# A change to a kernel

A Trainium2 kernel in Tile for eight cores. Each change is traced through the code before it is run; then its result is given, and at the end why.

## The inputs

From the reference program:

~~~python
kernel_name = 'mk_xattn_ffn_d1_seqx_r8_8a40aa'
~~~

The reference program's inputs, by name, type and shape, before any split over the cores:

~~~text
x: bfloat16 [4, 256, 128]
ctx_768: bfloat16 [4, 256, 96]
L0_xattn_q_w: bfloat16 [128, 128]
L0_xattn_q_b: bfloat16 [128]
L0_xattn_kv_w: bfloat16 [96, 256]
L0_xattn_kv_b: bfloat16 [256]
L0_xattn_proj_w: bfloat16 [128, 128]
L0_xattn_proj_b: bfloat16 [128]
L0_ffn_ln1_w: bfloat16 [128]
L0_ffn_ln2_w: bfloat16 [128]
L0_ffn_Wq: bfloat16 [128, 128]
L0_ffn_bq: bfloat16 [128]
L0_ffn_Wk: bfloat16 [128, 32]
L0_ffn_bk: bfloat16 [32]
L0_ffn_Wv: bfloat16 [128, 32]
L0_ffn_bv: bfloat16 [32]
L0_ffn_qn_w: bfloat16 [8]
L0_ffn_kn_w: bfloat16 [8]
L0_ffn_Wg: bfloat16 [8, 8]
L0_ffn_bg: bfloat16 [8]
L0_ffn_Wo: bfloat16 [128, 128]
L0_ffn_bo: bfloat16 [128]
L0_ffn_Wr: bfloat16 [128, 8]
L0_ffn_br: bfloat16 [8]
L0_ffn_W1: bfloat16 [8, 128, 512]
L0_ffn_b1: bfloat16 [8, 512]
L0_ffn_W2: bfloat16 [8, 256, 128]
L0_ffn_b2: bfloat16 [8, 128]
~~~

## The kernel

This version passes the check below. Lines that stand in the diff are not repeated here, as marked.

~~~python
# ... lines 1 to 4 stand in the diff
F32 = mybir.dt.float32
BF = mybir.dt.bfloat16
HF = mybir.dt.float16
U32 = mybir.dt.uint32
AF = mybir.ActivationFunctionType
OP = mybir.AluOpType
AX = mybir.AxisListType
NEG = -1.0e30
SC = 8.0 ** -0.5
def input_shard_spec():
    ab = ("core_a", "core_b")
    return {"x": (ab, "hbm", None), "ctx_768": (ab, None, None)}
def _core_table():
    inv = 1.0 / 10000.0 ** (np.arange(0, 8, 2, dtype=np.float32) / 8)
    t = np.arange(256, dtype=np.float32)
    f = t[:, None] * inv[None, :].astype(np.float32)
    c, s = np.cos(f), np.sin(f)
    tab = np.zeros((8, 128, 20), np.float32)
    for r in range(8):
        h = r % 2
        cc, ss = c[h * 128:(h + 1) * 128], s[h * 128:(h + 1) * 128]
        tab[r, :, 0:4] = cc
# ... lines 27 to 310 stand in the diff
        nc.vector.tensor_copy(oT2[:], p_oT2[:])
        p_wg = PS([128, 9], F32, "p_wg")
        nc.tensor.matmul(p_wg[:], e8[:], wg[:], start=True, stop=True)
        wgb = T([128, 16, 8], HF, "wgb")
        nc.vector.tensor_tensor(wgb[:], blk.rearrange("p (h d) -> p h d", d=8), p_wg[:, 0:8].unsqueeze(1).to_broadcast([128, 16, 8]), OP.mult)
        bgh = T([128, 1], F32, "bgh")
        nc.vector.tensor_scalar(bgh[:], p_wg[:, 8:9], 0.5, None, OP.mult)
        wof = T([128, 128], BF, "wof")
        nc.gpsimd.tensor_scalar(wof[:], wo[:], 0.5, None, OP.mult)
        p_g = PS([128, 128], F32, "p_g")
        nc.tensor.matmul(p_g[:], wgb[:].rearrange("p h d -> p (h d)"), oT2[:], start=True, stop=True)
        th = T([128, 128], F32, "th")
        nc.scalar.activation(th[:], p_g[:], AF.Tanh, scale=0.5, bias=bgh[:])
# ... lines 324 to 347 stand in the diff
        nc.vector.scalar_tensor_tensor(lg[:], p_lg[:], r3[:], brB[:], OP.mult, OP.add)
        mx = T([128, 8], F32, "mx")
        nc.vector.max(mx[:], lg[:])
        ix = T([128, 8], U32, "ix")
# ... lines 352 to 379 stand in the diff
            nc.tensor.matmul(p_u[:], hm[:, e, :], w1[:, e, :], start=False, stop=(e == 7))
        t2 = T([128, 256], F32, "t2")
        nc.scalar.activation(t2[:], p_u[:, 256:512], AF.Tanh, scale=0.5)
        act = T([128, 256], BF, "act")
        nc.vector.scalar_tensor_tensor(act[:], t2[:], 1.0, p_u[:, 0:256], OP.add, OP.mult)
        am = T([128, 2, 8, 128], BF, "am")
# ... lines 386 to 398 stand in the diff
        res = T([128, 128], BF, "res")
        nc.vector.tensor_tensor(res[:], p_y[:], xs[:], OP.add)
        fin = T([128, 8, 128], BF, "fin")
        with tc.collective(replica_groups=[list(range(8))], shared_outs=[fin[:]], sems=1) as cc:
            (recv,) = cc.sems
            inc = cc.remote_dma_broadcast_einops(fin[:], res[:], remote_sem=recv, repeat="R p f -> S p R f")
            cc.wait_inc(recv, inc, acquire=[fin[:]])
        nc.sync.dma_start(out=out[:, :, :].rearrange("b (h p) c -> p (b h) c", p=128), in_=fin[:])
~~~

## The check

Each version is built for the chip and then run in the instruction-level simulator with its race detector on. The run must end, and the outputs must be finite and agree with the reference within bounds. A version can fail by a data race, a semaphore race, a deadlock, NaN or inf, wrong values, a read of memory that it has not written, or a refusal by the build. The simulator fills memory that was never written with NaN and refuses most reads of bytes that still belong to an earlier tile. Tile gives a tile its slot at its first write; tiles of one tag take their slots in the order in which the code first writes them, while other ready work may be reordered; a deadlock over slots is found when the kernel is built.

## Change 1, to the kernel above

~~~diff
--- before.py
+++ after.py
@@ -1,4 +1,3 @@
-import math
 import numpy as np
 import concourse.bass as bass
 from concourse import mybir
@@ -27,284 +26,303 @@
         tab[r, :, 4:8] = cc
         tab[r, :, 8:12] = -ss
         tab[r, :, 12:16] = ss
-        tab[r, :, 16] = 0.0 if h else NEG
+        tab[r, :, 16] = float(h)
     return tab.reshape(8 * 128, 20)
-def _const_pack():
+def _small_pack():
     p = np.arange(128)
-    ident = np.eye(128, dtype=np.float32)
+    jm = ((p[:, None] // 8) % 4 == np.arange(4)[None, :]).astype(np.float32)
+    iota = np.tile(np.arange(8, dtype=np.float32), (128, 1))
+    return np.concatenate([jm, iota], axis=1)
+def _big_pack():
+    p = np.arange(128)
     causal = np.where(p[:, None] <= p[None, :], 0.0, NEG).astype(np.float32)
     block = (p[:, None] // 8 == p[None, :] // 8).astype(np.float32)
     e8 = np.zeros((128, 128), np.float32)
     e8[:8] = (np.arange(8)[:, None] == p[None, :] % 8)
-    jm = np.zeros((128, 128), np.float32)
-    jm[:4] = ((p[None, :] // 8) % 4 == np.arange(4)[:, None])
-    iota = np.tile(np.arange(8, dtype=np.float32), (128, 1))
-    delta = np.zeros((128, 512), np.float32)
-    for j in range(4):
-        delta[j, j * 128:(j + 1) * 128] = 1.0
-    return np.concatenate([ident, causal, block, e8, jm, delta, iota], axis=1)
+    return np.concatenate([causal, block, e8], axis=1)
 def kernel(tc, ins, outs):
     nc = tc.nc
     out = outs[0]
     W = lambda k: ins["L0_xattn_" + k]
     G = lambda k: ins["L0_ffn_" + k]
     row = lambda ap: ap[:].unsqueeze(0)
-    pack_np = _const_pack()
-    pack_d = nc.inline_tensor(pack_np, name="cpack")
+    col = lambda ap: ap[:].unsqueeze(1)
+    small_d = nc.inline_tensor(_small_pack(), name="csmall")
+    big_d = nc.inline_tensor(_big_pack(), name="cbig")
     core_d = nc.inline_tensor(_core_table(), name="ctab")
     with tc.sbuf_pool(name="sb", bufs=1) as sb, tc.psum_pool(name="ps", bufs=1) as ps:
         def T(shape, dt, name):
             return sb.tile(shape, dt, name=name)
         def PS(shape, dt, name, tag="mm", bufs=3):
             return ps.tile(shape, dt, name=name, tag=tag, bufs=bufs)
-        pid = nc.sync.partition_id()
+        def PSS(name):
+            return ps.tile([128, 2, 512], F32, name=name, tag="S", bufs=2)
+        nc.scalar.preload_act_table_set("natural_log_exp_and_others")
         x_sb = T([128, 128], BF, "x_sb")
         nc.sync.dma_start(out=x_sb[:], in_=ins["x"][:, :, :].rearrange("b n c -> (b n) c"))
         ctx_sb = T([128, 2, 96], BF, "ctx_sb")
-        nc.sync.dma_start(out=ctx_sb[:], in_=ins["ctx_768"][:, :, :].rearrange("b (k p) c -> p (b k) c", p=128))
-        cp = T([128, pack_np.shape[1]], F32, "cp")
-        nc.sync.dma_start(out=cp[:], in_=pack_d[:, :])
-        wq = T([128, 128], BF, "wq")
-        nc.sync.dma_start(out=wq[:], in_=W("q_w")[:, :])
+        nc.scalar.dma_start(out=ctx_sb[:], in_=ins["ctx_768"][:, :, :].rearrange("b (k p) c -> p (b k) c", p=128))
         wkv = T([97, 256], BF, "wkv")
         nc.sync.dma_start(out=wkv[0:96, :], in_=W("kv_w")[:, :])
-        nc.sync.dma_start(out=wkv[96:97, :], in_=row(W("kv_b")))
-        qb4 = T([4, 128], BF, "qb4")
-        nc.sync.dma_start(out=qb4[:], in_=row(W("q_b")).to_broadcast([4, 128]))
+        nc.scalar.dma_start(out=wkv[96:97, :], in_=row(W("kv_b")))
+        cs = T([128, 12], F32, "cs")
+        nc.sync.dma_start(out=cs[:], in_=small_d[:, :])
+        wq = T([128, 128], BF, "wq")
+        nc.scalar.dma_start(out=wq[:], in_=W("q_w")[:, :])
+        qbc = T([128, 1], BF, "qbc")
+        nc.sync.dma_start(out=qbc[:], in_=col(W("q_b")))
+        rows = T([1, 512], BF, "rows")
+        nc.sync.dma_start(out=rows[:, 0:128], in_=row(W("proj_b")))
         wp = T([128, 128], BF, "wp")
         nc.sync.dma_start(out=wp[:], in_=W("proj_w")[:, :])
-        rows = T([1, 512], BF, "rows")
-        nc.sync.dma_start(out=rows[:, 0:128], in_=row(W("proj_b")))
-        nc.sync.dma_start(out=rows[:, 128:256], in_=row(G("ln1_w")))
-        nc.sync.dma_start(out=rows[:, 256:384], in_=row(G("bo")))
-        core = T([128, 20], F32, "core")
-        nc.sync.dma_start(out=core[:], in_=core_d[bass.ds(pid * 128, 128), :])
-        wqkv = T([128, 352], BF, "wqkv")
+        wqkv = T([128, 192], BF, "wqkv")
         nc.sync.dma_start(out=wqkv[:, 0:128], in_=G("Wq")[:, :])
         nc.sync.dma_start(out=wqkv[:, 128:160], in_=G("Wk")[:, :])
         nc.sync.dma_start(out=wqkv[:, 160:192], in_=G("Wv")[:, :])
-        bqkv = T([1, 352], BF, "bqkv")
+        ln1c = T([128, 1], BF, "ln1c")
+        nc.sync.dma_start(out=ln1c[:], in_=col(G("ln1_w")))
+        bqkv = T([1, 192], BF, "bqkv")
         nc.sync.dma_start(out=bqkv[:, 0:128], in_=row(G("bq")))
         nc.sync.dma_start(out=bqkv[:, 128:160], in_=row(G("bk")))
         nc.sync.dma_start(out=bqkv[:, 160:192], in_=row(G("bv")))
         qkn = T([128, 2, 8], BF, "qkn")
         nc.sync.dma_start(out=qkn[:, 0, :], in_=row(G("qn_w")).to_broadcast([128, 8]))
         nc.sync.dma_start(out=qkn[:, 1, :], in_=row(G("kn_w")).to_broadcast([128, 8]))
+        pid = nc.sync.partition_id()
+        core = T([128, 20], F32, "core")
+        nc.sync.dma_start(out=core[:], in_=core_d[bass.ds(pid * 128, 128), :])
+        cb = T([128, 384], F32, "cb")
+        nc.sync.dma_start(out=cb[:], in_=big_d[:, :])
         wg = T([8, 9], BF, "wg")
         nc.sync.dma_start(out=wg[:, 0:8], in_=G("Wg")[:, :])
-        nc.sync.dma_start(out=wg[:, 8:9], in_=G("bg")[:].unsqueeze(1))
+        nc.sync.dma_start(out=wg[:, 8:9], in_=col(G("bg")))
         wo = T([128, 128], BF, "wo")
         nc.sync.dma_start(out=wo[:], in_=G("Wo")[:, :])
-        ln2r = T([128, 128], BF, "ln2r")
-        nc.sync.dma_start(out=ln2r[:], in_=row(G("ln2_w")).to_broadcast([128, 128]))
+        nc.sync.dma_start(out=rows[:, 128:256], in_=row(G("bo")))
         ln2c = T([128, 1], BF, "ln2c")
-        nc.sync.dma_start(out=ln2c[:], in_=G("ln2_w")[:].unsqueeze(1))
+        nc.sync.dma_start(out=ln2c[:], in_=col(G("ln2_w")))
         wr = T([128, 8], BF, "wr")
         nc.sync.dma_start(out=wr[:], in_=G("Wr")[:, :])
         brB = T([128, 8], BF, "brB")
         nc.sync.dma_start(out=brB[:], in_=row(G("br")).to_broadcast([128, 8]))
+        w1 = T([128, 8, 512], BF, "w1")
+        nc.sync.dma_start(out=w1[:], in_=G("W1")[:, :, :].rearrange("e d f -> d e f"))
+        w2 = T([128, 2, 8, 128], BF, "w2")
+        for k in range(2):
+            nc.sync.dma_start(out=w2[:, k, :, :], in_=G("W2")[:, k * 128:(k + 1) * 128, :].rearrange("e f d -> f e d"))
         b1 = T([8, 512], BF, "b1")
         nc.sync.dma_start(out=b1[:], in_=G("b1")[:, :])
         b2 = T([8, 128], BF, "b2")
         nc.sync.dma_start(out=b2[:], in_=G("b2")[:, :])
-        w1 = T([128, 8, 512], BF, "w1")
-        nc.sync.dma_start(out=w1[:], in_=G("W1")[:, :, :].rearrange("e d f -> d e f"))
-        w2 = T([128, 2, 8, 128], BF, "w2")
-        for k in range(2):
-            nc.sync.dma_start(out=w2[:, k, :, :], in_=G("W2")[:, k * 128:(k + 1) * 128, :].rearrange("e f d -> f e d"))
-        idf = cp[:, 0:128]
-        blk = cp[:, 256:384]
-        iota8 = cp[:, 1024:1032]
         idb = T([128, 128], BF, "idb")
-        nc.vector.tensor_copy(idb[:], idf)
         idh = T([128, 128], HF, "idh")
-        nc.gpsimd.tensor_copy(idh[:], idf)
-        half = T([128, 20], F32, "half")
-        nc.gpsimd.memset(half[:], -0.5)
-        wqm = T([128, 4, 4, 4, 8], BF, "wqm")
-        nc.gpsimd.memset(wqm[:], 0.0)
-        wq_v = wq[:].rearrange("c (g j d) -> c g j d", g=4, j=4)
-        for j in range(4):
-            nc.gpsimd.tensor_copy(wqm[:, j, :, j, :], wq_v[:, :, j, :])
-        qbm = T([4, 128], BF, "qbm")
-        nc.gpsimd.tensor_tensor(qbm[:], qb4[:], cp[0:4, 512:640], OP.mult)
-        delta = T([4, 512], BF, "delta")
-        d0 = 640
-        nc.gpsimd.tensor_copy(delta[:], cp[0:4, d0:d0 + 512])
-        iota8 = cp[:, d0 + 512:d0 + 520]
-        caus = T([128, 128], BF, "caus")
-        nc.gpsimd.tensor_copy(caus[:], cp[:, 128:256])
-        e8 = T([8, 128], BF, "e8")
-        nc.gpsimd.tensor_copy(e8[:], cp[0:8, 384:512])
+        idf = T([128, 128], F32, "idf")
+        cen = T([128, 128], F32, "cen")
         ones = T([1, 128], BF, "ones")
+        onef = T([128, 128], BF, "onef")
+        nc.gpsimd.memset(onef[:], 1.0)
+        nc.gpsimd.affine_select(idb[:], onef[:], pattern=[[-1, 128]], compare_op=OP.is_equal, fill=0.0, base=0, channel_multiplier=1)
         nc.gpsimd.memset(ones[:], 1.0)
-        onesc = T([128, 128], BF, "onesc")
-        nc.gpsimd.memset(onesc[:], 1.0)
+        nc.gpsimd.tensor_copy(idh[:], idb[:])
         ctxT = T([97, 256], BF, "ctxT")
         nc.gpsimd.memset(ctxT[96:97, :], 1.0)
+        vA = T([128, 2, 16, 9], HF, "vA")
+        nc.gpsimd.memset(vA[:], 1.0)
+        half = T([128, 1], F32, "half")
+        nc.gpsimd.memset(half[:], -0.5)
+        vB = T([128, 2, 4, 9], HF, "vB")
+        nc.gpsimd.memset(vB[:], 1.0)
+        nc.gpsimd.tensor_copy(idf[:], idb[:])
+        nc.gpsimd.tensor_scalar(cen[:], idf[:], 1.0 / 128, None, OP.subtract)
+        jm = cs[:, 0:4]
+        iota8 = cs[:, 4:12]
         p_ct = PS([96, 256], BF, "p_ct")
         for k in range(2):
             nc.tensor.transpose(p_ct[:, k * 128:(k + 1) * 128], ctx_sb[:, k, :], idb[:])
-        nc.vector.tensor_copy(ctxT[0:96, :], p_ct[:])
+        nc.scalar.copy(ctxT[0:96, :], p_ct[:])
         p_k = PS([128, 256], F32, "p_k")
         nc.tensor.matmul(p_k[:], wkv[:, 0:128], ctxT[:], start=True, stop=True)
         kT = T([128, 256], HF, "kT")
         nc.scalar.copy(kT[:], p_k[:])
-        vA = T([128, 2, 16, 9], HF, "vA")
-        nc.gpsimd.memset(vA[:], 1.0)
+        kM = T([128, 4, 256], HF, "kM")
+        for j in range(4):
+            eng = nc.vector if j < 2 else nc.gpsimd
+            eng.tensor_scalar(kM[:, j, :], kT[:], jm[:, j:j + 1], None, OP.mult)
         p_v = PS([128, 2, 128], F32, "p_v")
         for k in range(2):
             nc.tensor.matmul(p_v[:, k, :], ctxT[:, k * 128:(k + 1) * 128], wkv[:, 128:256], start=True, stop=True)
-            nc.vector.tensor_copy(vA[:, k, :, 0:8], p_v[:, k, :].rearrange("p (h d) -> p h d", d=8))
-        def ln_stats(src, name):
-            st = T([128, 6], F32, name + "_st")
-            nc.vector.bn_stats(st[:], src)
-            mv = T([128, 2], F32, name + "_mv")
-            nc.vector.bn_aggr(mv[:], st[:])
-            return mv
-        def rpow(src, name, mul, add):
-            n = src.shape[1]
+        nc.vector.tensor_copy(vA[:, :, :, 0:8], p_v[:].rearrange("p k (h d) -> p k h d", d=8))
+        def rsq(src, n, name, scale, eps):
             a = T([128, n], F32, name + "_a")
-            nc.vector.tensor_scalar(a[:], src, mul, add, OP.mult, OP.add)
+            nc.scalar.activation(a[:], src, AF.Ln, scale=scale, bias=eps)
             r = T([128, n], F32, name + "_r")
-            nc.gpsimd.tensor_tensor(r[:], a[:], half[:, 0:n], OP.pow)
+            nc.scalar.activation(r[:], a[:], AF.Exp, scale=-0.5)
             return r
-        mv0 = ln_stats(x_sb[:], "ln0")
-        r0 = rpow(mv0[:, 1:2], "r0", 1.0, 1e-5)
+        epsc = T([128, 4], F32, "epsc")
+        nc.gpsimd.memset(epsc[:, 0:1], 1e-5)
+        nc.gpsimd.memset(epsc[:, 1:2], 1e-11)
+        nc.gpsimd.memset(epsc[:, 2:3], 1e-6)
+        st0 = T([128, 6], F32, "st0")
+        nc.vector.bn_stats(st0[:], x_sb[:])
+        mv0 = T([128, 2], F32, "mv0")
+        nc.vector.bn_aggr(mv0[:], st0[:])
+        r0 = rsq(mv0[:, 1:2], 1, "r0", 1.0, epsc[:, 0:1])
         xl = T([128, 128], HF, "xl")
         nc.vector.tensor_scalar(xl[:], x_sb[:], mv0[:, 0:1], r0[:], OP.subtract, OP.mult)
         p_xT = PS([128, 128], HF, "p_xT")
         nc.tensor.transpose(p_xT[:], xl[:], idh[:])
         xlT = T([128, 128], HF, "xlT")
         nc.vector.tensor_copy(xlT[:], p_xT[:])
-        p_q = PS([128, 4, 128], F32, "p_q")
-        nc.tensor.matmul(p_q[:], qbm[:], delta[:].rearrange("k (j n) -> k j n", j=4), start=True, stop=False)
-        for j in range(4):
-            nc.tensor.matmul(p_q[:, j, :], wqm[:, j].rearrange("c g j d -> c (g j d)"), xlT[:], start=False, stop=(j == 3))
-        qT = T([128, 4, 128], HF, "qT")
-        nc.vector.tensor_copy(qT[:, 0:2, :], p_q[:, 0:2, :])
-        nc.scalar.copy(qT[:, 2:4, :], p_q[:, 2:4, :])
+        p_q = PS([128, 128], F32, "p_q")
+        nc.tensor.matmul(p_q[:], wq[:], xlT[:], start=True, stop=True)
+        qT = T([128, 128], HF, "qT")
+        qbf = T([128, 1], F32, "qbf")
+        nc.gpsimd.tensor_copy(qbf[:], qbc[:])
+        nc.vector.tensor_scalar(qT[:], p_q[:], qbf[:], None, OP.add)
         P1 = T([128, 2, 16, 128], BF, "P1")
         p_o = PS([128, 16, 9], F32, "p_o", tag="o", bufs=1)
-        for g in range(4):
+        rl = T([128, 16], F32, "rl")
+        o1 = T([128, 16, 8], HF, "o1")
+        def pv(po, P, V, heads, vidx):
+            for h in heads:
+                for k in range(2):
+                    nc.tensor.matmul(po[:, h, :], P[:, k, h, :], V[:, k, vidx(h), :], start=(k == 0), stop=(k == 1))
+        def norm_heads(po, r, o, a, b):
+            nc.vector.reciprocal(r[:, a:b], po[:, a:b, 8])
+            nc.vector.tensor_tensor(o[:, a:b, :], po[:, a:b, 0:8], r[:, a:b].unsqueeze(2).to_broadcast([128, b - a, 8]), OP.mult)
+        for gp in range(2):
             for k in range(2):
-                p_s = PS([128, 4, 128], F32, f"s{g}{k}", tag="S", bufs=4)
-                nc.tensor.matmul(p_s[:], kT[32 * g:32 * g + 32, k * 128:(k + 1) * 128], qT[32 * g:32 * g + 32], start=True, stop=True)
-                nc.scalar.activation(P1[:, k, 4 * g:4 * g + 4, :], p_s[:], AF.Exp, scale=SC)
-        for h in range(16):
-            for k in range(2):
-                nc.tensor.matmul(p_o[:, h, :], P1[:, k, h, :], vA[:, k, h, :], start=(k == 0), stop=(k == 1))
-                rl = T([128, 16], F32, "rl")
-        nc.vector.reciprocal(rl[:], p_o[:, :, 8])
-        o1 = T([128, 16, 8], HF, "o1")
-        nc.vector.tensor_tensor(o1[:], p_o[:, :, 0:8], rl[:].unsqueeze(2).to_broadcast([128, 16, 8]), OP.mult)
+                p_s = PSS(f"s{gp}{k}")
+                for j in range(4):
+                    for gg in range(2):
+                        g = 2 * gp + gg
+                        sl = slice(32 * g, 32 * g + 32)
+                        nc.tensor.matmul(p_s[:, gg, j * 128:(j + 1) * 128], kM[sl, j, k * 128:(k + 1) * 128], qT[sl, :], start=True, stop=True)
+                nc.scalar.activation(P1[:, k, 8 * gp:8 * gp + 8, :].rearrange("p h n -> p (h n)"), p_s[:].rearrange("p a f -> p (a f)"), AF.Exp, scale=SC)
+            pv(p_o, P1, vA, range(8 * gp, 8 * gp + 8), lambda h: h)
+        norm_heads(p_o, rl, o1, 0, 16)
+        wl = T([128, 192], F32, "wl")
+        ln1f = T([128, 1], F32, "ln1f")
+        nc.gpsimd.tensor_copy(ln1f[:], ln1c[:])
+        nc.gpsimd.tensor_scalar(wl[:], wqkv[:], ln1f[:], None, OP.mult)
+        p_wc = PS([128, 192], F32, "p_wc")
+        nc.tensor.matmul(p_wc[:], cen[:], wl[:], start=True, stop=True)
+        wc = T([128, 192], HF, "wc")
+        nc.vector.tensor_copy(wc[:], p_wc[:])
+        p_bb = PS([128, 192], F32, "p_bb")
+        nc.tensor.matmul(p_bb[:], ones[:], bqkv[:], start=True, stop=True)
+        bB = T([128, 192], F32, "bB")
+        nc.vector.tensor_copy(bB[:], p_bb[:])
+        qkf = T([128, 2, 8], F32, "qkf")
+        nc.gpsimd.tensor_scalar(qkf[:, 0, :], qkn[:, 0, :], SC, None, OP.mult)
+        nc.gpsimd.tensor_copy(qkf[:, 1, :], qkn[:, 1, :])
+        rope = T([128, 2, 20, 8], HF, "rope")
+        for t in range(2):
+            tb = core[:, 8 * t:8 * t + 8].unsqueeze(1)
+            nc.gpsimd.tensor_tensor(rope[:, t, 0:16, :], tb.to_broadcast([128, 16, 8]), qkf[:, 0:1, :].to_broadcast([128, 16, 8]), OP.mult)
+            nc.gpsimd.tensor_tensor(rope[:, t, 16:20, :], tb.to_broadcast([128, 4, 8]), qkf[:, 1:2, :].to_broadcast([128, 4, 8]), OP.mult)
+        caus = T([128, 128], BF, "caus")
+        nc.gpsimd.tensor_copy(caus[:], cb[:, 0:128])
+        blk = cb[:, 128:256]
+        e8 = T([8, 128], BF, "e8")
+        nc.gpsimd.tensor_copy(e8[:], cb[0:8, 256:384])
         p_oT = PS([128, 128], HF, "p_oT")
         nc.tensor.transpose(p_oT[:], o1[:].rearrange("p h d -> p (h d)"), idh[:])
         oT = T([128, 128], HF, "oT")
         nc.vector.tensor_copy(oT[:], p_oT[:])
         p_x1 = PS([128, 128], F32, "p_x1")
         nc.tensor.matmul(p_x1[:], ones[:], rows[:, 0:128], start=True, stop=False)
+        nc.tensor.matmul(p_x1[:], idb[:], x_sb[:], start=False, stop=False)
         nc.tensor.matmul(p_x1[:], oT[:], wp[:], start=False, stop=True)
-        x1 = T([128, 128], F32, "x1")
-        nc.vector.tensor_tensor(x1[:], p_x1[:], x_sb[:], OP.add)
-        mv1 = ln_stats(x1[:], "ln1")
-        r1 = rpow(mv1[:, 1:2], "r1", 1.0, 1e-5)
-        r2 = rpow(mv1[:, 1:2], "r2", 1.0 + 1e-6, 1e-11)
-        hh = T([128, 128], HF, "hh")
-        nc.vector.tensor_scalar(hh[:], x1[:], mv1[:, 0:1], r2[:], OP.subtract, OP.mult)
-        z = T([128, 128], F32, "z")
-        nc.vector.tensor_scalar(z[:], x1[:], mv1[:, 0:1], r1[:], OP.subtract, OP.mult)
-        p_l1 = PS([128, 1], F32, "p_l1")
-        nc.tensor.matmul(p_l1[:], rows[:, 128:256], ones[:, 0:1], start=True, stop=True)
-        ln1c = T([128, 1], F32, "ln1c")
-        nc.vector.tensor_copy(ln1c[:], p_l1[:])
-        p_hT = PS([128, 128], HF, "p_hT")
-        nc.tensor.transpose(p_hT[:], hh[:], idh[:])
-        hT = T([128, 128], HF, "hT")
-        nc.vector.tensor_scalar(hT[:], p_hT[:], ln1c[:], None, OP.mult)
-        sw_o = wqkv[:, 192:352].rearrange("c (h t d) -> c h t d", t=2, d=4)
-        sw_i = wqkv[:, 0:160].rearrange("c (h t d) -> c h t d", t=2, d=4)
-        bs_o = bqkv[:, 192:352].rearrange("c (h t d) -> c h t d", t=2, d=4)
-        bs_i = bqkv[:, 0:160].rearrange("c (h t d) -> c h t d", t=2, d=4)
-        for t in range(2):
-            nc.gpsimd.tensor_copy(sw_o[:, :, t, :], sw_i[:, :, 1 - t, :])
-            nc.gpsimd.tensor_copy(bs_o[:, :, t, :], bs_i[:, :, 1 - t, :])
-        qkf = T([128, 2, 8], F32, "qkf")
-        nc.gpsimd.tensor_copy(qkf[:], qkn[:])
-        rope = T([128, 2, 20, 8], F32, "rope")
-        for t in range(2):
-            tb = core[:, 8 * t:8 * t + 8].unsqueeze(1)
-            nc.gpsimd.tensor_tensor(rope[:, t, 0:16, :], tb.to_broadcast([128, 16, 8]), qkf[:, 0:1, :].to_broadcast([128, 16, 8]), OP.mult)
-            nc.gpsimd.tensor_tensor(rope[:, t, 16:20, :], tb.to_broadcast([128, 4, 8]), qkf[:, 1:2, :].to_broadcast([128, 4, 8]), OP.mult)
-        p_qkv = PS([128, 352], F32, "p_qkv")
-        nc.tensor.matmul(p_qkv[:], ones[:], bqkv[:], start=True, stop=False)
-        nc.tensor.matmul(p_qkv[:], hT[:], wqkv[:], start=False, stop=True)
+        p_x1T = PS([128, 128], F32, "p_x1T")
+        nc.tensor.matmul(p_x1T[:], rows[:, 0:128], ones[:], start=True, stop=False)
+        nc.tensor.matmul(p_x1T[:], x_sb[:], idb[:], start=False, stop=False)
+        nc.tensor.matmul(p_x1T[:], wp[:], oT[:], start=False, stop=True)
+        x1T = T([128, 128], HF, "x1T")
+        nc.scalar.copy(x1T[:], p_x1T[:])
+        st1 = T([128, 6], F32, "st1")
+        nc.vector.bn_stats(st1[:], p_x1[:])
+        mv1 = T([128, 2], F32, "mv1")
+        nc.vector.bn_aggr(mv1[:], st1[:])
+        r2 = rsq(mv1[:, 1:2], 1, "r2", 1.0 + 1e-6, epsc[:, 1:2])
+        p_qkv = PS([128, 192], F32, "p_qkv")
+        nc.tensor.matmul(p_qkv[:], x1T[:], wc[:], start=True, stop=True)
+        qs = T([128, 160], HF, "qs")
+        nc.vector.scalar_tensor_tensor(qs[:], p_qkv[:, 0:160], r2[:], bB[:, 0:160], OP.mult, OP.add)
+        send = T([128, 168], HF, "send")
         sq = T([128, 160], F32, "sq")
-        nc.scalar.activation(sq[:], p_qkv[:, 0:160], AF.Square)
-        m1 = T([128, 160], F32, "m1")
-        nc.vector.tensor_tensor(m1[:], p_qkv[:, 0:160], rope[:, 0].rearrange("p h d -> p (h d)"), OP.mult)
-        m2 = T([128, 160], F32, "m2")
-        nc.vector.tensor_tensor(m2[:], p_qkv[:, 192:352], rope[:, 1].rearrange("p h d -> p (h d)"), OP.mult)
+        nc.scalar.activation(sq[:], qs[:], AF.Square)
+        m1 = T([128, 20, 8], HF, "m1")
+        m2 = T([128, 20, 8], HF, "m2")
+        m3 = T([128, 20, 8], HF, "m3")
+        qsv = qs[:].rearrange("p (h d) -> p h d", d=8)
+        nc.vector.tensor_tensor(m1[:], qsv, rope[:, 0], OP.mult)
+        nc.vector.tensor_tensor(m2[:, :, 0:4], qsv[:, :, 4:8], rope[:, 1, :, 0:4], OP.mult)
+        nc.vector.tensor_tensor(m2[:, :, 4:8], qsv[:, :, 0:4], rope[:, 1, :, 4:8], OP.mult)
         ssq = T([128, 20], F32, "ssq")
         nc.vector.tensor_reduce(ssq[:], sq[:].rearrange("p (h d) -> p h d", d=8), AX.X, OP.add)
-        rn = rpow(ssq[:], "rn", 0.125, 1e-6)
-        m3 = T([128, 160], F32, "m3")
+        rn = rsq(ssq[:], 20, "rn", 0.125, epsc[:, 2:3])
         nc.vector.tensor_tensor(m3[:], m1[:], m2[:], OP.add)
-        qh = T([128, 16, 8], HF, "qh")
         kh = T([128, 4, 4, 8], HF, "kh")
-        m3v = m3[:].rearrange("p (h d) -> p h d", d=8)
-        for j in range(4):
-            nc.vector.tensor_tensor(kh[:, :, j, :], m3v[:, 16:20], rn[:, 16:20].unsqueeze(2).to_broadcast([128, 4, 8]), OP.mult)
-        nc.vector.tensor_tensor(qh[:], m3v[:, 0:16], rn[:, 0:16].unsqueeze(2).to_broadcast([128, 16, 8]), OP.mult)
-        send = T([128, 160], HF, "send")
-        nc.scalar.copy(send[:, 128:160], p_qkv[:, 160:192])
+        nc.vector.tensor_copy(kh[:], m3[:, 16:20].unsqueeze(2).to_broadcast([128, 4, 4, 8]))
         p_kT = PS([128, 128], HF, "p_kT")
         nc.tensor.transpose(p_kT[:], kh[:].rearrange("p g j d -> p (g j d)"), idh[:])
-        nc.scalar.copy(send[:, 0:128], p_kT[:])
-        every = T([128, 8, 160], HF, "every")
+        nc.vector.scalar_tensor_tensor(send[:, 128:160], p_qkv[:, 160:192], r2[:], bB[:, 160:192], OP.mult, OP.add)
+        nc.gpsimd.tensor_copy(send[:, 160:168].bitcast(F32), rn[:, 16:20])
+        nc.vector.tensor_copy(send[:, 0:128], p_kT[:])
+        qh = T([128, 16, 8], HF, "qh")
+        nc.vector.tensor_tensor(qh[:], m3[:, 0:16], rn[:, 0:16].unsqueeze(2).to_broadcast([128, 16, 8]), OP.mult)
+        p_qT = PS([128, 128], HF, "p_qT")
+        nc.tensor.transpose(p_qT[:], qh[:].rearrange("p h d -> p (h d)"), idh[:])
+        q2T = T([128, 128], HF, "q2T")
+        nc.vector.tensor_copy(q2T[:], p_qT[:])
+        kO = T([128, 2, 4, 128], HF, "kO")
+        for j in range(4):
+            eng = nc.vector if j < 2 else nc.gpsimd
+            eng.tensor_scalar(kO[:, 0, j, :], send[:, 0:128], jm[:, j:j + 1], None, OP.mult)
+        every = T([128, 8, 168], HF, "every")
         with tc.collective(replica_groups=[list(range(8))], shared_outs=[every[:]], sems=1) as cc:
             (recv,) = cc.sems
             inc = cc.remote_dma_broadcast_einops(every[:], send[:], remote_sem=recv, repeat="R p f -> S p R f")
             cc.wait_inc(recv, inc, acquire=[every[:]])
         pidv = nc.vector.partition_id()
-        oth = T([128, 160], HF, "oth")
+        oth = T([128, 168], HF, "oth")
         nc.vector.tensor_copy(oth[:], every[:, bass.ds((pidv // 2) * 2, 1), :].rearrange("p o f -> p (o f)"))
-        p_qT = PS([128, 128], HF, "p_qT")
-        nc.tensor.transpose(p_qT[:], qh[:].rearrange("p h d -> p (h d)"), idh[:])
-        q2T = T([128, 4, 128], HF, "q2T")
-        jm = T([128, 4], F32, "jm")
-        p_jm = PS([128, 4], F32, "p_jm")
-        nc.tensor.matmul(p_jm[:], cp[0:4, 512:640], cp[0:4, 0:4], start=True, stop=True)
-        nc.vector.tensor_copy(jm[:], p_jm[:])
         for j in range(4):
-            if j % 2 == 0:
-                nc.vector.tensor_scalar(q2T[:, j, :], p_qT[:], jm[:, j:j + 1], None, OP.mult)
-            else:
-                nc.scalar.activation(q2T[:, j, :], p_qT[:], AF.Copy, scale=jm[:, j:j + 1])
-        vB = T([128, 2, 4, 9], HF, "vB")
-        nc.gpsimd.memset(vB[:], 1.0)
+            nc.vector.tensor_scalar(kO[:, 1, j, :], oth[:, 0:128], jm[:, j:j + 1], None, OP.mult)
         nc.gpsimd.tensor_copy(vB[:, 0, :, 0:8], send[:, 128:160].rearrange("p (g d) -> p g d", d=8))
         nc.gpsimd.tensor_copy(vB[:, 1, :, 0:8], oth[:, 128:160].rearrange("p (g d) -> p g d", d=8))
+        vF = T([128, 4, 9], HF, "vF")
+        nc.gpsimd.tensor_scalar(vF[:], vB[:, 1], core[:, 16:17], None, OP.mult)
+        r1 = rsq(mv1[:, 1:2], 1, "r1", 1.0, epsc[:, 0:1])
+        z = T([128, 128], F32, "z")
+        nc.vector.tensor_scalar(z[:], p_x1[:], mv1[:, 0:1], r1[:], OP.subtract, OP.mult)
+        x1 = T([128, 128], F32, "x1")
+        nc.vector.tensor_copy(x1[:], p_x1[:])
         P2 = T([128, 2, 16, 128], BF, "P2")
-        for k in range(2):
-            src = send if k == 0 else oth
-            for g in range(4):
-                p_s = PS([128, 4, 128], F32, f"t{g}{k}", tag="S", bufs=4)
+        p_o2 = PS([128, 16, 9], F32, "p_o2", tag="o", bufs=1)
+        for k in range(2):
+            rk = (rn[:, 16:20] if k == 0 else oth[:, 160:168].bitcast(F32))
+            for gp in range(2):
+                p_s = PSS(f"t{gp}{k}")
                 if k == 0:
-                    nc.tensor.matmul(p_s[:], idb[:], caus[:].unsqueeze(1).to_broadcast([128, 4, 128]), start=True, stop=False)
-                nc.tensor.matmul(p_s[:], src[32 * g:32 * g + 32, 0:128], q2T[32 * g:32 * g + 32], start=(k == 1), stop=True)
-                if k == 0:
-                    nc.scalar.activation(P2[:, k, 4 * g:4 * g + 4, :], p_s[:], AF.Exp, scale=SC)
-                else:
-                    nc.scalar.activation(P2[:, k, 4 * g:4 * g + 4, :], p_s[:], AF.Exp, scale=SC, bias=core[:, 16:17])
-        p_o2 = PS([128, 16, 9], F32, "p_o2", tag="o", bufs=1)
+                    for gg in range(2):
+                        nc.tensor.matmul(p_s[:, gg, :].rearrange("p (j n) -> p j n", j=4), idb[:], caus[:].unsqueeze(1).to_broadcast([128, 4, 128]), start=True, stop=False)
+                for j in range(4):
+                    for gg in range(2):
+                        g = 2 * gp + gg
+                        sl = slice(32 * g, 32 * g + 32)
+                        nc.tensor.matmul(p_s[:, gg, j * 128:(j + 1) * 128], kO[sl, k, j, :], q2T[sl, :], start=(k == 1), stop=(k == 1 or j == 3))
+                for gg in range(2):
+                    g = 2 * gp + gg
+                    nc.scalar.activation(P2[:, k, 4 * g:4 * g + 4, :].rearrange("p h n -> p (h n)"), p_s[:, gg, :], AF.Exp, scale=rk[:, g:g + 1])
         for h in range(16):
-            for k in range(2):
-                nc.tensor.matmul(p_o2[:, h, :], P2[:, k, h, :], vB[:, k, h // 4, :], start=(k == 0), stop=(k == 1))
+            nc.tensor.matmul(p_o2[:, h, :], P2[:, 0, h, :], vB[:, 0, h // 4, :], start=True, stop=False)
+            nc.tensor.matmul(p_o2[:, h, :], P2[:, 1, h, :], vF[:, h // 4, :], start=False, stop=True)
+        nc.scalar.preload_act_table_set("exp_and_others")
         rl2 = T([128, 16], F32, "rl2")
-        nc.vector.reciprocal(rl2[:], p_o2[:, :, 8])
         o2 = T([128, 16, 8], HF, "o2")
-        nc.vector.tensor_tensor(o2[:], p_o2[:, :, 0:8], rl2[:].unsqueeze(2).to_broadcast([128, 16, 8]), OP.mult)
+        norm_heads(p_o2, rl2, o2, 0, 16)
         p_oT2 = PS([128, 128], HF, "p_oT2")
         nc.tensor.transpose(p_oT2[:], o2[:].rearrange("p h d -> p (h d)"), idh[:])
         oT2 = T([128, 128], HF, "oT2")
@@ -324,24 +342,29 @@
         og = T([128, 128], HF, "og")
         nc.vector.scalar_tensor_tensor(og[:], th[:], 1.0, oT2[:], OP.add, OP.mult)
         p_x2 = PS([128, 128], F32, "p_x2")
-        nc.tensor.matmul(p_x2[:], ones[:], rows[:, 256:384], start=True, stop=False)
+        nc.tensor.matmul(p_x2[:], ones[:], rows[:, 128:256], start=True, stop=False)
         nc.tensor.matmul(p_x2[:], og[:], wof[:], start=False, stop=True)
         x2 = T([128, 128], F32, "x2")
         nc.vector.tensor_tensor(x2[:], p_x2[:], z[:], OP.add)
+        x2h = T([128, 128], HF, "x2h")
+        nc.gpsimd.tensor_copy(x2h[:], x2[:])
         xs = T([128, 128], F32, "xs")
         nc.gpsimd.tensor_tensor(xs[:], x2[:], x1[:], OP.add)
         wrf = T([128, 8], F32, "wrf")
-        nc.gpsimd.tensor_tensor(wrf[:], wr[:], ln2c[:].to_broadcast([128, 8]), OP.mult)
+        ln2f = T([128, 1], F32, "ln2f")
+        nc.gpsimd.tensor_copy(ln2f[:], ln2c[:])
+        nc.gpsimd.tensor_scalar(wrf[:], wr[:], ln2f[:], None, OP.mult)
+        p_xT2 = PS([128, 128], F32, "p_xT2")
+        nc.tensor.transpose(p_xT2[:], x2[:], idf[:])
         junk = T([128, 128], F32, "junk")
         ss2 = T([128, 1], F32, "ss2")
         nc.scalar.activation(junk[:], x2[:], AF.Square, accum_out=ss2[:])
-        r3 = rpow(ss2[:], "r3", 1.0 / 128, 1e-6)
-        h2 = T([128, 128], BF, "h2")
-        nc.vector.scalar_tensor_tensor(h2[:], x2[:], r3[:], ln2r[:], OP.mult, OP.mult)
-        p_xT2 = PS([128, 128], F32, "p_xT2")
-        nc.tensor.transpose(p_xT2[:], x2[:], idf)
         x2T = T([128, 128], F32, "x2T")
+        r3a = T([128, 1], F32, "r3a")
+        nc.vector.tensor_scalar(r3a[:], ss2[:], 1.0 / 128, 1e-6, OP.mult, OP.add)
         nc.vector.tensor_copy(x2T[:], p_xT2[:])
+        r3 = T([128, 1], F32, "r3")
+        nc.gpsimd.tensor_tensor(r3[:], r3a[:], half[:], OP.pow)
         p_lg = PS([128, 8], F32, "p_lg")
         nc.tensor.matmul(p_lg[:], x2T[:], wrf[:], start=True, stop=True)
         lg = T([128, 8], F32, "lg")
@@ -352,28 +375,37 @@
         nc.vector.max_index(ix[:], mx[:], lg[:])
         ixf = T([128, 1], F32, "ixf")
         nc.vector.tensor_copy(ixf[:], ix[:, 0:1])
+        ohr = T([128, 8], F32, "ohr")
+        nc.vector.tensor_scalar(ohr[:], iota8, ixf[:], r3[:], OP.is_equal, OP.mult)
         oh = T([128, 8], F32, "oh")
-        nc.vector.tensor_scalar(oh[:], iota8, ixf[:], None, OP.is_equal)
+        nc.gpsimd.tensor_scalar(oh[:], iota8, ixf[:], None, OP.is_equal)
         ohb = T([128, 8], BF, "ohb")
         nc.gpsimd.tensor_copy(ohb[:], oh[:])
-        D = T([128, 8, 128], BF, "D")
-        for e in range(8):
-            if e % 2 == 0:
-                nc.vector.tensor_scalar(D[:, e, :], idb[:], oh[:, e:e + 1], None, OP.mult)
-            else:
-                nc.scalar.activation(D[:, e, :], idb[:], AF.Copy, scale=oh[:, e:e + 1])
+        def diag(dst, s, engs):
+            for e in range(8):
+                if engs[e] == "v":
+                    nc.vector.tensor_scalar(dst[:, e, :], idh[:], s[:, e:e + 1], None, OP.mult)
+                elif engs[e] == "p":
+                    nc.gpsimd.tensor_scalar(dst[:, e, :], idh[:], s[:, e:e + 1], None, OP.mult)
+                else:
+                    nc.scalar.activation(dst[:, e, :], idh[:], AF.Copy, scale=s[:, e:e + 1])
+        Dr = T([128, 8, 128], HF, "Dr")
+        diag(Dr, ohr, "vvvavvaa")
+        D = T([128, 8, 128], HF, "D")
+        diag(D, oh, "pppppppp")
         p_ot = PS([8, 128], F32, "p_ot")
         nc.tensor.matmul(p_ot[:], ohb[:], idb[:], start=True, stop=True)
         ohT = T([8, 128], BF, "ohT")
         nc.scalar.copy(ohT[:], p_ot[:])
-        hm = T([128, 8, 128], BF, "hm")
+        hm = T([128, 8, 128], HF, "hm")
+        p_h = PSS("p_h")
         for a in range(2):
-            p_h = PS([128, 4, 128], F32, f"p_h{a}", tag="S", bufs=4)
-            nc.tensor.matmul(p_h[:], h2[:], D[:, 4 * a:4 * a + 4, :], start=True, stop=True)
+            nc.tensor.matmul(p_h[:, a, :], x2h[:], Dr[:, 4 * a:4 * a + 4, :], start=True, stop=True)
+            dst = hm[:, 4 * a:4 * a + 4, :].rearrange("p e n -> p (e n)")
             if a == 0:
-                nc.vector.tensor_copy(hm[:, 0:4, :], p_h[:])
+                nc.vector.tensor_scalar(dst, p_h[:, a, :], ln2f[:], None, OP.mult)
             else:
-                nc.scalar.copy(hm[:, 4:8, :], p_h[:])
+                nc.scalar.activation(dst, p_h[:, a, :], AF.Copy, scale=ln2f[:])
         p_u = PS([128, 512], F32, "p_u")
         nc.tensor.matmul(p_u[:], ohT[:], b1[:], start=True, stop=False)
         for e in range(8):
@@ -386,13 +418,14 @@
         p_y = PS([128, 128], F32, "p_y")
         nc.tensor.matmul(p_y[:], ohT[:], b2[:], start=True, stop=False)
         for k in range(2):
+            p_a = PSS(f"p_a{k}")
             for a in range(2):
-                p_a = PS([128, 4, 128], F32, f"p_a{k}{a}", tag="S", bufs=4)
-                nc.tensor.matmul(p_a[:], act[:, k * 128:(k + 1) * 128], D[:, 4 * a:4 * a + 4, :], start=True, stop=True)
+                nc.tensor.matmul(p_a[:, a, :], act[:, k * 128:(k + 1) * 128], D[:, 4 * a:4 * a + 4, :], start=True, stop=True)
+                dst = am[:, k, 4 * a:4 * a + 4, :].rearrange("p e n -> p (e n)")
                 if a == 0:
-                    nc.vector.tensor_scalar(am[:, k, 0:4, :], p_a[:], 0.5, None, OP.mult)
+                    nc.vector.tensor_scalar(dst, p_a[:, a, :], 0.5, None, OP.mult)
                 else:
-                    nc.scalar.activation(am[:, k, 4:8, :], p_a[:], AF.Copy, scale=0.5)
+                    nc.scalar.activation(dst, p_a[:, a, :], AF.Copy, scale=0.5)
         for k in range(2):
             for e in range(8):
                 nc.tensor.matmul(p_y[:], am[:, k, e, :], w2[:, k, e, :], start=False, stop=(k == 1 and e == 7))
~~~

### Trace

1. The diff, in order.
 - Constants: the pack splits into `small_d` (`jm`, iota) and `big_d` (causal, block, e8). `core[:, 16]` becomes `float(h)`.
 - Loads: two queues; `wqkv` and `bqkv` shrink to 192 columns; `rows[:, 128:256]` now holds `bo`.
 - Identities come from `affine_select`.
 - Attention 1: masked `kM`, plain `qT`, and `p_s` as [128, 2, 512] under tag S with bufs=2.
 - `rsq` replaces most pow calls by Ln and Exp.
 - Projection: `p_x1` and `p_x1T`, centred weights `wc`, `bB`, and rope on `qs`.
 - `send`, `every` and `oth` grow to 168 columns, with `rn` bitcast into 160:168.
 - Attention 2: `kO`, `rk` as exp scale, `vF`.
 - FFN: `x2h`, `Dr`, `D`, `hm`, `p_h`, `p_a`.

2. PSUM space. Tag mm has three slots of at most 2 KiB, so 3 banks. Tag S has 2 × 4096 bytes, so 4 banks. Tag o has 1 bank. That is 8 banks, or 16 KiB, exactly what a partition has. Each matmul writes `p_s[:, gg, ...]`, one 512-column bank.

3. Does `p_x1` hold a slot too long? It is read by `bn_stats`, then by `z` and the `x1` copy, printed after the collective. Meanwhile `p_x1T`, `p_qkv`, `p_kT` and `p_qT` need slots. Two slots stay free; and `z` and `x1` need only `p_x1`, `mv1` and `r1`, not `p_kT` or `oth`. Even a slot wait of `p_kT` on them has no cycle.

4. First attention. For gp=0, k=0, j=0, groups 0 and 1 write banks 0 and 1 of the first S slot. For gp=1, k=0, groups 2 and 3 write that slot again after the Exp that reads it. Different row tiles within one tile use different banks. Each j has `start=True`, which clears the whole bank's bits. The Trainium skill's PSUM page says this clears bits and not data, and no later matmul adds to an earlier j. The head index is 8gp + 4gg + j, matching the Exp destination. The last trip gp=1, gg=1, j=3 gives head 15. `jm[p,j]` keeps partitions 8j to 8j+7 of each 32, so only that head's eight rows contribute. `qbf` adds q's bias per row.

5. Second attention accumulation. For k=0 the causal matmul starts each bank, then four j matmuls add with `start=False`; `stop` comes at j=3. For k=1 each j starts by itself. Bits are set where an add is needed, so the mask survives. `rn` multiplies -1e30 and stays finite: with epsilon 1e-6, `rn` is at most 1000.

6. Projection algebra. `p_x1T` takes `rows` with `ones`, `x_sb` with `idb`, and `wp` with `oT`: channel rows, token columns, equal to the transpose of `p_x1`. `cen` is symmetric, so `x1T` times `wc` is the centred product. `r2` uses (1+1e-6)·var + 1e-11, as before. `bB` is added after `r2`, so the bias is unscaled. The swapped columns are read as `qsv[:, :, 4:8]` and `0:4`, which replaces the swapped weights.

7. Does K lose its norm? `kh` is copied from `m3` without `rn`. The keys are the partitions of `p_s`, and `rk[:, g:g + 1]` scales each by its own value; SC sits in `qkf[:, 0, :]`. The algebra holds provided `rk` reaches the other half.

8. Even cores: `core[:, 16]` is 0, so `vF` is zero including its denominator column. P2 for k=1 is a finite exp times 0. Odd cores take 1. `epsc[:, 3]` is unwritten but unread.

9. FFN. `p_h` contracts tokens of `x2h` with `Dr`, giving channel rows; `ln2f` per row follows. `ohr` carries `r3`. `D` has no `r3`, as `am` needs. `r3` is written before `lg` and `ohr`. `ones`, `idf`, `idh`, `blk` and `e8` are all written under their names. The vector engine reads bank a=0 and the scalar engine a=1.

10. The transport of `rn`. `nc.gpsimd.tensor_copy(send[:, 160:168].bitcast(F32), rn[:, 16:20])` puts four fp32 words into eight fp16 slots at byte 320, which is 4-byte aligned. `every` rows are 336 bytes, aligned too. The broadcast moves `send[:]` as HF. Then `nc.vector.tensor_copy(oth[:], every[...])` reads all 168 columns as fp16, including these eight.

11. Are those eight slots numbers? The high half of a value near 1 is about 0x3F80, a finite fp16. The low half is sixteen low mantissa bits of an Exp result, close to arbitrary. An fp16 whose five exponent bits are all ones is inf or NaN: one pattern in 32. There are 128 × 4 = 512 low halves per core, so about 16 are inf or NaN. The Trainium skill's vector page says the engine computes in FP32 internally; this copy has HF on both sides, so its operand is read as fp16 elements.

12. What does that do to the value? A changed payload alters only low mantissa bits of `rn`, below 2^-7 relative, so the final numbers would survive. But an instruction then reads and writes fp16 inf and NaN on the way, which the check names as a failure. No line masks these columns or copies them under an integer or fp32 view.

13. Weighing. Banks, groups, slots, order and algebra close. What stays open is the HF copy of bitcast fp32 words into `oth`; it meets non-finite fp16 patterns on practically any random input, on every schedule. The forecast is a NaN or inf on the way at that copy. The doubt is whether the check inspects values in a copy whose consumer views them as fp32.

Verdict before the run: it produces NaN or inf (chance of passing: 50 in 100).

### Result

The version produced NaN or inf.

~~~text
concourse.bass_interp.WorkerFailure: Worker process crashed during simulation: 1 (exit code 1), 2 (exit code 1)
Worker 1 raised bass_rust.NonfiniteError: send_347 has 22 nan elements, 0.10230654761904763%
(The other workers' errors are in this exception's `raised`, and on stderr.)
~~~

## Trying a fix

Steps 10 and 11 found it. Worker 1's `send_347` has 22 NaN elements, 0.1023 % of 128 × 168 fp16 slots, near step 11's estimate; `send` already fails, before `oth`. The repair must carry `rn` as fp16 numbers: a high part and a remainder fill all eight columns.

~~~diff
--- before.py
+++ after.py
@@ -269,5 +269,6 @@
         nc.tensor.transpose(p_kT[:], kh[:].rearrange("p g j d -> p (g j d)"), idh[:])
         nc.vector.scalar_tensor_tensor(send[:, 128:160], p_qkv[:, 160:192], r2[:], bB[:, 160:192], OP.mult, OP.add)
-        nc.gpsimd.tensor_copy(send[:, 160:168].bitcast(F32), rn[:, 16:20])
+        nc.gpsimd.tensor_copy(send[:, 160:164], rn[:, 16:20])
+        nc.gpsimd.tensor_tensor(send[:, 164:168], rn[:, 16:20], send[:, 160:164], OP.subtract)
         nc.vector.tensor_copy(send[:, 0:128], p_kT[:])
         qh = T([128, 16, 8], HF, "qh")
@@ -293,4 +294,6 @@
         nc.gpsimd.tensor_copy(vB[:, 0, :, 0:8], send[:, 128:160].rearrange("p (g d) -> p g d", d=8))
         nc.gpsimd.tensor_copy(vB[:, 1, :, 0:8], oth[:, 128:160].rearrange("p (g d) -> p g d", d=8))
+        rko = T([128, 4], F32, "rko")
+        nc.gpsimd.tensor_tensor(rko[:], oth[:, 160:164], oth[:, 164:168], OP.add)
         vF = T([128, 4, 9], HF, "vF")
         nc.gpsimd.tensor_scalar(vF[:], vB[:, 1], core[:, 16:17], None, OP.mult)
@@ -303,5 +306,5 @@
         p_o2 = PS([128, 16, 9], F32, "p_o2", tag="o", bufs=1)
         for k in range(2):
-            rk = (rn[:, 16:20] if k == 0 else oth[:, 160:168].bitcast(F32))
+            rk = rn[:, 16:20] if k == 0 else rko[:]
             for gp in range(2):
                 p_s = PSS(f"t{gp}{k}")
~~~

`rn` is at most about 1000, so both fp16 parts are finite, and every column of `send` is still written. `rko` rebuilds the scale in fp32 to about 22 bits. The 168-column transport and its counts stay; `rko` adds 32 bytes per partition and no PSUM. What remains is a fault hidden behind the first, such as a tolerance or a later hazard in the rewritten attention or FFN. Chance of passing: 80 in 100.

The patched version passed the check.

The run confirms that finite fp16 contents in `send` pass; the patched version was not run on a chip. The patch cures the fault: no non-finite fp16 pattern is stored any more. It gives up the exact fp32 `rn` for the other half and adds a Pool operation on each side. "The repair must carry `rn` as fp16 numbers" is too strong: a separate F32 tile, broadcast as F32, would also supply finite contents, though untested.

## Why change 1 failed

The message decides the case: the simulator refused `send` for NaN patterns counted as fp16 elements, although their last consumer views them as fp32. The message does not name the instruction; it was likely the broadcast, which takes all of `send[:]` as HF. Before the change, `rn` was multiplied into `kh`, so `send` held only fp16 numbers and no packed words.

On a chip only the checker objects: a broadcast moves bytes, and even a numeric fp16 copy that altered a NaN payload would disturb only low mantissa bits of `rn`.

The trace in hindsight. Steps 10 and 11 decided it. Step 13 places the fault late, "a NaN or inf on the way at that copy"; the message names `send`, which the copy into `oth` does not read. Step 10 had already noted that the broadcast moves `send[:]` as HF.

Step 7's proviso about `rk` is settled by the patched version, which carries the scale to the other half as two fp16 parts and adds them in `rko`. Step 13's doubt, whether values are inspected although their last consumer views them as fp32, is settled for `send`, whose elements were counted as HF. The printed error says nothing about the copy into `oth`.

To carry over. When fp32 values are packed by bitcast into a 16-bit float tile, check every reader that takes the tile under its own dtype, a broadcast included: where the low mantissa bits are arbitrary, about one low half in 32 is a non-finite fp16 pattern.
